# A change to a kernel

A Trainium2 kernel in raw Bass. Each change is traced through the code before it is run; then its result is given, and at the end why.

## The inputs

From the reference program:

~~~python
kernel_name = 'mk_adj_resnorm_d2_adj_r2_8524ec'
_drawn_inputs = setup_inputs
def setup_inputs(seed: int=0):
    np.random.seed(seed)
    _w = jnp.asarray
    def _rec_inputs():
        import jax
        import jax.numpy as jnp
        _gk = jax.random.key(seed)
        x = -0.0002928 + 1 * jax.random.normal(jax.random.fold_in(_gk, 1), (4096, 256), jnp.float32)
        _a = jax.random.bernoulli(jax.random.fold_in(_gk, 2), 0.00390625, (4096, 4096))
        _a = jnp.logical_or(_a, jnp.swapaxes(_a, -1, -2))
        _a = jnp.logical_or(_a, jnp.eye(4096, dtype=bool))
        _af = _a.astype(jnp.float32)
        adj = _af
        return (x, adj)
    x, adj = _rec_inputs()
    def _L0_gnn_setup():
        import jax, jax.numpy as jnp
        import numpy as np
        N = 4096
        D_IN = 256
        D_OUT = 256
        NEG_BIG = -9000000000000000.0
        key = jax.random.key(seed)
        kx, ka, kw, kb, kn, ke = jax.random.split(key, 6)
        x = jax.random.normal(kx, (N, D_IN), dtype=jnp.float32)
        adj = (jax.random.uniform(ka, (N, N)) > 0.9).astype(jnp.float32)
        stdv = 1.0 / np.sqrt(D_OUT)
        weight = jax.random.uniform(kw, (D_IN, D_OUT), minval=-stdv, maxval=stdv, dtype=jnp.float32)
        bias = jax.random.uniform(kb, (D_OUT,), minval=-stdv, maxval=stdv, dtype=jnp.float32)
        node_w = jax.random.uniform(kn, (D_IN, 1), minval=-1.0, maxval=1.0, dtype=jnp.float32)
        stdv_e = 1.0 / np.sqrt(D_IN)
        edge_w = jax.random.uniform(ke, (D_IN, D_IN), minval=-stdv_e, maxval=stdv_e, dtype=jnp.float32)
        return {'x': x, 'adj': adj, 'weight': weight, 'bias': bias, 'node_w': node_w, 'edge_w': edge_w}
    _L0_gnn_all = _L0_gnn_setup()
    _L0_gnn_in = {k: v for k, v in _L0_gnn_all.items() if k in ('weight', 'bias', 'node_w', 'edge_w')}
    del _L0_gnn_all
    def _L1_gnn_setup():
        import jax, jax.numpy as jnp
        import numpy as np
        N, NIN, NOUT = (4096, 256, 256)
        key = jax.random.key(seed)
        k1, k2, k3 = jax.random.split(key, 3)
        H = jax.random.normal(k1, (N, NIN), dtype=jnp.float32)
        adj_matrix = jax.random.uniform(k2, (N, N), dtype=jnp.float32)
        W = jax.random.normal(k3, (NOUT, NIN), dtype=jnp.float32) / np.sqrt(NIN)
        b = jnp.zeros((NOUT,), dtype=jnp.float32)
        return {'H': H, 'adj_matrix': adj_matrix, 'W': W, 'b': b}
    _L1_gnn_all = _L1_gnn_setup()
    _L1_gnn_in = {k: v for k, v in _L1_gnn_all.items() if k in ('W', 'b')}
    del _L1_gnn_all
    return {'x': x, 'adj': adj, 'L0_gnn_weight': _L0_gnn_in['weight'], 'L0_gnn_bias': _L0_gnn_in['bias'], 'L0_gnn_node_w': _L0_gnn_in['node_w'], 'L0_gnn_edge_w': _L0_gnn_in['edge_w'], 'L1_gnn_W': _L1_gnn_in['W'], 'L1_gnn_b': _L1_gnn_in['b']}
def setup_inputs(seed=0):
    import zlib
    import numpy as np
    out = dict(_drawn_inputs(seed))
    spreads = {'L1_gnn_b': (0.0, 0.1)}
    factors = {'L0_gnn_weight': 108.49, 'L0_gnn_node_w': 62.425}
    for name, (base, spread) in spreads.items():
        noise = np.random.default_rng([zlib.crc32(name.encode()), seed]).standard_normal(out[name].shape)
        drawn = base * np.exp(spread * noise) if base else spread * noise
        out[name] = jnp.asarray(drawn.astype(out[name].dtype))
    for name, factor in factors.items():
        out[name] = (out[name] * factor).astype(out[name].dtype)
    return out
~~~

## The kernel

This version passes the check below. Parts that the changes do not touch are left out, as marked.

~~~python
from contextlib import ExitStack
import concourse.bass as bass
from concourse import mybir
P = 128
ALU = mybir.AluOpType
ACT = mybir.ActivationFunctionType
AX = mybir.AxisListType
F32 = mybir.dt.float32
I32 = mybir.dt.int32
F16 = mybir.dt.float16
BF16 = mybir.dt.bfloat16
RMAX = bass.bass_isa.ReduceOp.max
RADD = bass.bass_isa.ReduceOp.add
NEG_BIG = -9000000000000000.0
EPS = 1e-5
RSQRT_SEED = 0x5F3759DF
RSQRT_STEPS = 3
P_SCALE = 4096.0
G_SCALE = 2048.0
def rows(t, i):
    return t[:, bass.ds(i, 1), :].rearrange("p a d -> p (a d)")
def split_path(nc, flag, adj16, x, adj, w0, b0, node_w, edge_w, w1, b1, out):
    N, D = x.shape
    NB = N // P
    KD = D // P
    CH = 512
    C = N // CH
    TJ = CH // P
    HALF = N // 2
    HC = HALF // CH
    WC = 2 * CH
    W = N // WC
    TW = WC // P
    GR = CH // P
    NG = NB // GR
    with ExitStack() as ctx:
        def sb(name, shape, dt=F32):
            return ctx.enter_context(nc.sbuf_tensor("s_" + name, shape, dt))
        def psum(name, shape, dt=F32):
            return ctx.enter_context(nc.psum_tensor("s_" + name, shape, dt))
        def sem(name):
            return ctx.enter_context(nc.semaphore("s_" + name))
        hT = sb("hT", [P, 2, KD, N], F16)
        sup = sb("sup", [P, NB, 2 * D], F16)
        x1 = sb("x1", [P, NB, D])
        A = sb("A", [P, 2, HALF])
        A16 = sb("A16", [P, 2, N], F16)
        M = sb("M", [P, 2, N])
        colsum = sb("colsum", [P, N], F16)
        negs = sb("negs", [P, 2, CH], BF16)
        PH = sb("PH", [P, 4, CH], F16)
        PL = sb("PL", [P, 4, CH], F16)
        AT = [PH[:, 2 * i:2 * i + 2, :].rearrange("p a n -> p (a n)") for i in range(2)] + \
             [PL[:, 2 * i:2 * i + 2, :].rearrange("p a n -> p (a n)") for i in range(2)]
        hI = sb("hI", [P, 2, 2, KD, P], F16)
        edge_sb = sb("edge_sb", [P, KD, D])
        w0n = sb("w0n", [P, KD, D + 1])
        w1T = sb("w1T", [P, KD, D])
        b0_sb = sb("b0_sb", [P, D])
        b1_sb = sb("b1_sb", [P, D])
        ident = sb("ident", [P, P])
        ident16 = sb("ident16", [P, P], F16)
        ones = sb("ones", [P, P])
        ones16 = sb("ones16", [P, 2], F16)
        unequal = sb("unequal", [P, NB * C])
        chunk_junk = sb("chunk_junk", [P, CH], F16)
        h_guard = sb("h_guard", [P, NG])
        sup_guard = sb("sup_guard", [P, NB])
        guard = sb("guard", [P, 6])
        logits = sb("logits", [P, NB])
        att = sb("att", [P, NB])
        small = sb("small", [P, 8])
# ... lines 73 to 78 left out
        nv = sb("nv", [P, NB])
        ny = sb("ny", [P, NB])
        nt = sb("nt", [P, NB])
        dinv = sb("dinv", [P, NB])
        dscaled = sb("dscaled", [P, NB])
        dunscaled = sb("dunscaled", [P, NB])
        scratch = sb("scratch", [P, 1])
        y = sb("y", [P, D])
        y2 = sb("y2", [P, D])
        hm = sb("hm", [P, D])
        hmT = sb("hmT", [P, KD, P])
        th = sb("th", [P, D])
        obuf = sb("obuf", [P, 2, D])
# ... lines 92 to 96 left out
        E = [E4[:, i * CH:(i + 1) * CH] for i in range(4)]
        EA, EB = E4[:, 0:2 * CH], E4[:, 2 * CH:4 * CH]
        T2 = psum("T2", [P, 2 * CH])
        T = [T2[:, i * CH:(i + 1) * CH] for i in range(2)]
        T16 = [t.bitcast(F16) for t in T]
        O = [psum(f"O{i}", [P, CH]) for i in range(2)]
        S4 = T + [o[:, :] for o in O]
        w_loaded = sem("w_loaded")
        x1_loaded = sem("x1_loaded")
        xg_loaded = [sem(f"xg_loaded{i}") for i in range(2)]
        a_loaded = [sem(f"a_loaded{i}") for i in range(2)]
        a16_stored = [sem(f"a16_stored{i}") for i in range(2)]
        a16_loaded = [sem(f"a16_loaded{i}") for i in range(2)]
        ident_zero = sem("ident_zero")
        consts = sem("consts")
        bias_ready = sem("bias_ready")
        bias_copied = sem("bias_copied")
# ... lines 114 to 120 left out
        h_split = sem("h_split")
# ... lines 122 to 129 left out
        a16_ready = sem("a16_ready")
        a_checked = sem("a_checked")
        a16_summed = sem("a16_summed")
        negs_ready = sem("negs_ready")
        e_ready = sem("e_ready")
        e_masked = sem("e_masked")
# ... lines 136 to 170 left out
        def _(sp):
            sp.dma_start(edge_sb[:, :, :], edge_w.rearrange("(k p) d -> p k d", p=P)).then_inc(w_loaded, 16)
            sp.dma_start(w0n[:, :, 0:D], w0.rearrange("(k p) d -> p k d", p=P)).then_inc(w_loaded, 16)
            sp.dma_start(w0n[:, :, D:D + 1], node_w.rearrange("(k p) d -> p k d", p=P),
                         allow_slow_non_contiguous=True).then_inc(w_loaded, 16)
            sp.dma_start(w1_sb[:, :, :], w1.rearrange("(k p) d -> p k d", p=P)).then_inc(w_loaded, 16)
            sp.dma_start(b0_row[:, :], b0.rearrange("(a d) -> a d", a=1)).then_inc(w_loaded, 16)
            sp.dma_start(b1_row[:, :], b1.rearrange("(a d) -> a d", a=1)).then_inc(w_loaded, 16)
            for g in range(2):
                sp.dma_start(xg[g], x_groups[g]).then_inc(xg_loaded[g], 16)
            with sp.Fori(2, NG - 1, 2) as g0:
                for b in range(2):
                    g = g0 + b
                    sp.wait_ge(xt_ready, g - 1)
                    sp.dma_start(xg[b], x_groups[bass.ds(g, 1)].rearrange("a p r d -> (a p) r d")
                                 ).then_inc(xg_loaded[b], 16)
            sp.dma_start(x1[:, :, :], x_rows).then_inc(x1_loaded, 16)
            sp.wait_ge(xt_ready, NG)
            for h in range(2):
                sp.dma_start(A[:, h, :], adj_halves[0, h]).then_inc(a_loaded[h], 16)
            for h in range(2):
                sp.wait_ge(a_checked, HC * (h + 1))
                sp.dma_start(A[:, h, :], adj_halves[1, h]).then_inc(a_loaded[h], 16)
            with sp.Fori(0, NB - 3, 2) as i0:
                for b in range(2):
                    i = i0 + b
                    for h in range(2):
                        sp.wait_ge(a_checked, C * (i + 1) + HC * (h + 1))
                        sp.dma_start(A[:, h, :], adj_halves[bass.ds(i + 2, 1), h].rearrange("a p n -> (a p) n")
                                     ).then_inc(a_loaded[h], 16)
                    sp.wait_ge(a16_ready, C * (i + 1))
                    sp.dma_start(adj16_rows[bass.ds(i, 1)].rearrange("a p n -> (a p) n"), A16[:, b, :]
                                 ).then_inc(a16_stored[b], 16)
            for b in range(2):
                sp.wait_ge(a16_ready, C * (NB - 1 + b))
                sp.dma_start(adj16_rows[NB - 2 + b], A16[:, b, :]).then_inc(a16_stored[b], 16)
            for b in range(2):
                sp.wait_ge(a16_stored[b], 8 * NB)
                sp.wait_ge(negs_ready, C * NB)
                sp.wait_ge(a16_summed, NB)
            for b in range(2):
                sp.dma_start(A16[:, b, :], adj16_rows[b]).then_inc(a16_loaded[b], 16)
            with sp.Fori(0, NB - 3, 2) as j0:
                for b in range(2):
                    j = j0 + b
                    sp.wait_ge(at_ready, W * (j + 1))
                    sp.dma_start(A16[:, b, :], adj16_rows[bass.ds(j + 2, 1)].rearrange("a p n -> (a p) n")
                                 ).then_inc(a16_loaded[b], 16)
                    sp.wait_ge(y_ready, j + 1)
                    sp.dma_start(out_rows[bass.ds(j, 1)].rearrange("a p d -> (a p) d"), obuf[:, b, :]
                                 ).then_inc(stored[b], 16)
            for b in range(2):
# ... lines 223 to 227 left out
        def _(pe):
            pe.wait_ge(consts, 6)
            pe.wait_ge(w_loaded, 96)
            nc.tensor.matmul(O[0][:, 0:D], ones[0:1, :], b0_row[:, :], start=True, stop=True)
# ... lines 232 to 238 left out
            def transpose_group(g, b):
                pe.wait_ge(xg_loaded[b], 8 * (g - b) + 16)
                for k in range(KD):
                    for r in range(GR):
                        last = nc.tensor.transpose(EA[:, k * CH + r * P:k * CH + (r + 1) * P],
                                                   xg[b][:, r, k * P:(k + 1) * P], ident[:, :])
                last.then_inc(xt_ready, 1)
            def project_group(g, b, first=False):
                pe.wait_ge(xt_copied_act, g + 1)
                pe.wait_ge(xt_copied_dve, g + 1)
                if not first:
                    pe.wait_ge(h_split, g)
                for m in range(KD):
                    for k in range(KD):
# ... lines 253 to 262 left out
            def next_transpose(g, b):
                pe.wait_ge(xt_copied_act, g)
                pe.wait_ge(xt_copied_dve, g)
                transpose_group(g, b)
            transpose_group(0, 0)
            pe.wait_ge(bias_copied, 1)
            pe.wait_ge(wt_copied, 1)
            next_transpose(1, 1)
# ... lines 271 to 279 left out
            project_group(NG - 1, 1)
            def scores(i, b, first=False):
                pe.wait_ge(hi_staged, i + 1)
                for c in range(C):
                    if not (first and c < 4):
                        pe.wait_ge(e_masked, C * i + c - 3)
                    terms = [(k, s, m) for k in range(KD) for s, m in ((0, 0), (0, 1), (1, 0))]
                    for n, (k, s, m) in enumerate(terms):
                        last = nc.tensor.matmul(E[c % 4], hI[:, b, s, k, :], hT[:, m, k, c * CH:(c + 1) * CH],
                                                start=(n == 0), stop=(n == len(terms) - 1))
                    last.then_inc(e_ready, 1)
            def transpose_chunk(i, b, c, first=False):
                pe.wait_ge(p_ready, C * i + c + 1)
                if not (first and c < 2):
                    pe.wait_ge(t_split, C * i + c - 1)
                for t in range(TJ):
                    col = c * CH + t * P
                    last = nc.tensor.transpose(T[c % 2][:, t * P:(t + 1) * P], M[:, b, col:col + P], ident[:, :])
                last.then_inc(t_ready, 1)
            def product_chunk(i, b, c):
                pe.wait_ge(t_high, C * i + c + 1)
                pe.wait_ge(t_split, C * i + c + 1)
                for t in range(TJ):
                    j = c * TJ + t
                    nc.tensor.matmul(O[b][:, :], PH[:, c % 4, t * P:(t + 1) * P], sup[:, j, :],
                                     start=(j == 0), stop=False)
                    last = nc.tensor.matmul(O[b][:, 0:D], PL[:, c % 4, t * P:(t + 1) * P], sup[:, j, 0:D],
                                            start=False, stop=(j == NB - 1))
                last.then_inc(pv_done, 1)
            def attend(i, b, first=False):
                for c in range(C):
                    transpose_chunk(i, b, c, first)
                    if c == 1 and not first:
                        pe.wait_ge(o_read, i - 1)
                    if c > 0:
                        product_chunk(i, b, c - 1)
                product_chunk(i, b, C - 1)
            pe.wait_ge(h_split, NG)
            pe.wait_ge(sup_split, NG)
            scores(0, 0, first=True)
            scores(1, 1)
# ... lines 321 to 329 left out
            attend(NB - 1, 1)
            pe.wait_ge(a16_summed, NB)
            for t in range(NB):
                last = nc.tensor.matmul(E4[:, t:t + 1], colsum[:, t * P:(t + 1) * P], ones16[:, 0:1],
                                        start=True, stop=True)
            last.then_inc(deg_ready, 1)
            def transpose_adj(j, b, w, first=False):
                if w == 0:
                    pe.wait_ge(a16_loaded[b], 8 * (j - b) + 16)
                if not (first and w < 2):
                    pe.wait_ge(at_copied, W * j + w - 1)
                for t in range(TW):
                    col = w * WC + t * P
                    last = nc.tensor.transpose(T16[w % 2][:, t * P:(t + 1) * P], A16[:, b, col:col + P],
                                               ident16[:, :])
                last.then_inc(at_ready, 1)
            def aggregate_chunk(j, b, w, first=False):
                pe.wait_ge(at_copied, W * j + w + 1)
                if first:
                    pe.wait_ge(g_split, TW * (w + 1))
                for t in range(TW):
                    jj = w * TW + t
                    last = nc.tensor.matmul(O[b][:, :], AT[w % 4][:, t * P:(t + 1) * P], sup[:, jj, :],
                                            start=(jj == 0), stop=(jj == NB - 1))
                last.then_inc(ag_done, 1)
            def hm_transpose(j):
                pe.wait_ge(hm_ready, j + 1)
                for k in range(KD):
                    last = nc.tensor.transpose(E[0][:, k * P:(k + 1) * P], hm[:, k * P:(k + 1) * P], ident[:, :])
                last.then_inc(hmt_ready, 1)
            def hm_linear(j, first=False):
                pe.wait_ge(hmt_copied, j + 1)
                if not first:
                    pe.wait_ge(lin_biased, j)
                for k in range(KD):
                    last = nc.tensor.matmul(E[1][:, 0:D], hmT[:, k, :], w1T[:, k, :],
                                            start=(k == 0), stop=(k == KD - 1))
                last.then_inc(lin_ready, 1)
            def aggregate(j, b, first=False, second=False):
                for w in range(W):
                    transpose_adj(j, b, w, first)
                    if w == 1 and not (first or second):
                        pe.wait_ge(o2_read, j - 1)
                    if w > 0:
                        aggregate_chunk(j, b, w - 1, first)
                    if w == 2 and not first:
                        hm_transpose(j - 1)
                    if w == 3 and not first:
                        hm_linear(j - 1, first=second)
                aggregate_chunk(j, b, W - 1, first)
            pe.wait_ge(t_split, C * NB)
            pe.wait_ge(o_read, NB)
            aggregate(0, 0, first=True)
            aggregate(1, 1, second=True)
            with pe.Fori(2, NB - 1, 2) as j0:
                for b in range(2):
                    aggregate(j0 + b, b)
            hm_transpose(NB - 1)
            hm_linear(NB - 1)
        @block.gpsimd
        def _(pool):
            nc.gpsimd.memset(ident[:, :], 0.0).then_inc(ident_zero, 1)
            nc.gpsimd.memset(ident16[:, :], 0.0).then_inc(ident_zero, 1)
            nc.gpsimd.memset(ones[:, :], 1.0).then_inc(consts, 1)
            nc.gpsimd.memset(ones16[:, :], 1.0).then_inc(consts, 1)
            pool.wait_ge(ident_zero, 2)
            for m in (ident, ident16):
                nc.gpsimd.affine_select(out=m[:, :], in_=m[:, :], compare_op=ALU.not_equal, fill=1.0, base=0,
                                        pattern=[[-1, P]], channel_multiplier=1).then_inc(consts, 1)
            nc.gpsimd.memset(colsum[:, :], 0.0).then_inc(consts, 1)
            nc.gpsimd.memset(guard[:, :], 0.0).then_inc(consts, 1)
            pool.wait_ge(bias_copied, 1)
            pool.wait_ge(x1_loaded, 16)
            pool.wait_ge(h_split, NG)
            def stage(i, b):
                for s in range(2):
                    last = nc.gpsimd.tensor_copy(hI[:, b, s, :, :], hT[:, s, :, bass.ds(i * P, P)])
                last.then_inc(hi_staged, 1)
            def add_bias(i):
                nc.gpsimd.tensor_tensor(rows(x1, i), rows(x1, i), b0_sb[:, :], ALU.add).then_inc(x_biased, 1)
            def add_columns(i, b, first=False):
                pool.wait_ge(a16_ready, C * (i + 1))
                if not first:
                    pool.wait_ge(a16_summed, i)
                nc.gpsimd.tensor_tensor(colsum[:, :], colsum[:, :], A16[:, b, :], ALU.add).then_inc(a16_summed, 1)
            stage(0, 0)
            stage(1, 1)
            pool.wait_ge(node_dve, 1)
            nc.gpsimd.partition_all_reduce(small[:, 1:2], small[:, 0:1], P, RMAX).then_inc(node_pool, 1)
            pool.wait_ge(node_act, 1)
            nc.gpsimd.partition_all_reduce(small[:, 4:5], small[:, 3:4], P, RADD).then_inc(node_pool, 1)
            pool.wait_ge(consts, 6)
            add_bias(0)
            add_columns(0, 0, first=True)
            add_bias(1)
            add_columns(1, 1)
            with pool.Fori(2, NB - 1, 2) as i0:
                for b in range(2):
                    i = i0 + b
                    pool.wait_ge(e_ready, C * (i - 1))
                    stage(i, b)
                    add_bias(i)
                    add_columns(i, b)
            pool.wait_ge(bad_rows, 1)
            nc.gpsimd.partition_all_reduce(guard[:, 5:6], guard[:, 4:5], P, RMAX).then_inc(bad_all, 1)
        @block.scalar
        def _(act):
            act.wait_ge(bias_ready, 1)
            nc.scalar.copy(b0_sb[:, :], O[0][:, 0:D])
            nc.scalar.copy(b1_sb[:, :], O[1][:, 0:D]).then_inc(bias_copied, 1)
            act.wait_ge(wt_ready, 1)
            nc.scalar.copy(w1T[:, :, :], T[0].rearrange("p (k n) -> p k n", k=KD)).then_inc(wt_copied, 1)
            def copy_group(g, b, first=False):
                act.wait_ge(xt_ready, g + 1)
                if not first:
                    act.wait_ge(sup_ready, g - 1)
                nc.scalar.copy(xT[b][:, 0, :], EA[:, 0:CH]).then_inc(xt_copied_act, 1)
            def high_parts(g):
                act.wait_ge(h_ready, g + 1)
                nc.scalar.copy(hT[:, 0, :, bass.ds(g * CH, CH)], EB.rearrange("p (k n) -> p k n", k=KD)
                               ).then_inc(h_high, 1)
                act.wait_ge(sup_ready, g + 1)
                for r in range(GR):
                    last = nc.scalar.copy(rows(sup, g * GR + r)[:, 0:D], S4[r][:, 0:D])
                last.then_inc(sup_high, 1)
            copy_group(0, 0, first=True)
            copy_group(1, 1, first=True)
            with act.Fori(0, NG - 3, 2) as g0:
                for b in range(2):
                    high_parts(g0 + b)
                    copy_group(g0 + b + 2, b)
            high_parts(NG - 2)
            high_parts(NG - 1)
            act.wait_ge(node_dve, 2)
            nc.scalar.activation(att[:, :], logits[:, :], ACT.Exp, bias=small[:, 2:3], scale=1.0,
                                 accum_out=small[:, 3:4]).then_inc(node_act, 1)
            def exps(i, b, c):
                if c == 0:
                    act.wait_ge(negmax_ready, i + 1)
                nc.scalar.activation(M[:, b, c * CH:(c + 1) * CH], M[:, b, c * CH:(c + 1) * CH], ACT.Exp,
                                     bias=negmax[:, b:b + 1], scale=1.0,
                                     accum_out=chunksum[:, b, c:c + 1]).then_inc(p_ready, 1)
            def high_transposed(i, c, first=False):
                act.wait_ge(t_ready, C * i + c + 1)
                if not (first and c < 4):
                    act.wait_ge(pv_done, C * i + c - 3)
                nc.scalar.activation(PH[:, c % 4, :], T[c % 2], ACT.Copy, scale=P_SCALE).then_inc(t_high, 1)
            def attend(i, b, first=False, last=False):
                for c in range(C):
                    high_transposed(i, c, first)
                    if not last:
                        exps(i + 1, (b + 1) % 2, c)
            for c in range(C):
                exps(0, 0, c)
            attend(0, 0, first=True)
            attend(1, 1)
            with act.Fori(2, NB - 3, 2) as i0:
                for b in range(2):
                    attend(i0 + b, b)
            attend(NB - 2, 0)
            attend(NB - 1, 1, last=True)
            act.wait_ge(d_ready, 1)
            act.wait_ge(row_done, NB)
            with act.Fori(0, NB, 1) as j:
                nc.scalar.activation(rows(sup, j)[:, 0:D], rows(x1, j), ACT.Copy, scale=dscaled[:, bass.ds(j, 1)]
                                     ).then_inc(g_high, 1)
            def copy_adj(j, w, first=False):
                act.wait_ge(at_ready, W * j + w + 1)
                if not first:
                    act.wait_ge(ag_done, W * j + w - 3)
                nc.scalar.copy(AT[w % 4], T16[w % 2]).then_inc(at_copied, 1)
            def copy_hmT(j):
                act.wait_ge(hmt_ready, j + 1)
                nc.scalar.copy(hmT[:, :, :], E[0][:, 0:D].rearrange("p (k n) -> p k n", k=KD)
                               ).then_inc(hmt_copied, 1)
            def tanh(j):
                act.wait_ge(lin_biased, j + 1)
                nc.scalar.activation(th[:, :], th[:, :], ACT.Tanh).then_inc(tanh_done, 1)
            def aggregate(j, first=False):
                for w in range(W):
                    copy_adj(j, w, first)
                    if w == 2 and not first:
                        copy_hmT(j - 1)
                if not first:
                    tanh(j - 1)
            aggregate(0, first=True)
            with act.Fori(1, NB, 1) as j:
                aggregate(j)
            copy_hmT(NB - 1)
            tanh(NB - 1)
        @block.vector
        def _(dve):
            links = [0]
            def link(ins):
                links[0] = links[0] + 1
                ins.then_inc(dve_chain, 1)
                dve.wait_ge(dve_chain, links[0])
            def carry_wait():
                nc.vector.memset(scratch[:, :], 0.0)
            def rsqrt(v, r, t):
                link(nc.vector.tensor_scalar(r.bitcast(I32), v.bitcast(I32), -0.5, float(RSQRT_SEED),
                                             ALU.mult, ALU.add))
                for _ in range(RSQRT_STEPS):
                    link(nc.vector.scalar_tensor_tensor(out=t, in0=r, scalar=-0.5, in1=r, op0=ALU.mult,
                                                        op1=ALU.mult))
                    link(nc.vector.tensor_tensor(t, t, v, ALU.mult))
                    link(nc.vector.scalar_tensor_tensor(out=r, in0=t, scalar=1.5, in1=r, op0=ALU.add,
                                                        op1=ALU.mult))
            def copy_group(g, b, first=False):
                dve.wait_ge(xt_ready, g + 1)
                if not first:
                    dve.wait_ge(sup_ready, g - 1)
                nc.vector.tensor_copy(xT[b][:, 1, :], EA[:, CH:2 * CH]).then_inc(xt_copied_dve, 1)
            def low_parts(g):
                dve.wait_ge(h_high, g + 1)
                nc.vector.scalar_tensor_tensor(
                    out=hT[:, 1, :, bass.ds(g * CH, CH)], in0=EB.rearrange("p (k n) -> p k n", k=KD), scalar=1.0,
                    in1=hT[:, 0, :, bass.ds(g * CH, CH)], op0=ALU.mult, op1=ALU.subtract,
                    accum_out=h_guard[:, bass.ds(g, 1)]).then_inc(h_split, 1)
                dve.wait_ge(sup_high, g + 1)
                for r in range(GR):
                    j = g * GR + r
                    nc.vector.scalar_tensor_tensor(
                        out=rows(sup, j)[:, D:2 * D], in0=S4[r][:, 0:D], scalar=1.0, in1=rows(sup, j)[:, 0:D],
                        op0=ALU.mult, op1=ALU.subtract, accum_out=sup_guard[:, bass.ds(j, 1)])
                    last = nc.vector.tensor_copy(logits[:, bass.ds(j, 1)], S4[r][:, D:D + 1])
                last.then_inc(sup_split, 1)
            copy_group(0, 0, first=True)
            copy_group(1, 1, first=True)
            with dve.Fori(0, NG - 3, 2) as g0:
                for b in range(2):
                    low_parts(g0 + b)
                    copy_group(g0 + b + 2, b)
            low_parts(NG - 2)
            low_parts(NG - 1)
            dve.wait_ge(sup_split, NG)
            nc.vector.tensor_reduce(small[:, 0:1], logits[:, :], AX.X, ALU.max).then_inc(node_dve, 1)
            dve.wait_ge(node_pool, 1)
            nc.vector.tensor_scalar(small[:, 2:3], small[:, 1:2], -1.0, None, ALU.mult).then_inc(node_dve, 1)
            def zeros_and_ones(i, b, c):
                h = c // HC
                col = (c % HC) * CH
                if c % HC == 0:
                    dve.wait_ge(a_loaded[h], 16 * (i + 1))
                a, a16 = A[:, h, col:col + CH], A16[:, b, c * CH:(c + 1) * CH]
                nc.vector.tensor_scalar(a16, a, 0.0, None, ALU.is_gt).then_inc(a16_ready, 1)
                dve.wait_ge(a16_ready, C * i + c + 1)
                nc.vector.scalar_tensor_tensor(out=chunk_junk[:, :], in0=a, scalar=1.0, in1=a16, op0=ALU.mult,
                                               op1=ALU.not_equal, accum_out=unequal[:, bass.ds(i * C + c, 1)]
                                               ).then_inc(a_checked, 1)
            def free_a16(i, b):
                dve.wait_ge(a16_stored[b], 8 * (i - b))
                dve.wait_ge(a16_summed, i - 1)
            def mask_and_max(i, b, first=False):
                def mask(c):
                    nc.vector.tensor_scalar(negs[:, c % 2, :], A16[:, b, c * CH:(c + 1) * CH], 1.0, -NEG_BIG,
                                            ALU.subtract, ALU.mult).then_inc(negs_ready, 1)
                if not first:
                    dve.wait_ge(e_masked, C * i)
                dve.wait_ge(a16_ready, C * (i + 1))
                mask(0)
                for c in range(C):
                    dve.wait_ge(negs_ready, C * i + c + 1)
                    dve.wait_ge(e_ready, C * i + c + 1)
                    if not (first and c == 0):
                        dve.wait_ge(e_masked, C * i + c)
                    if c + 1 < C:
                        mask(c + 1)
                    else:
                        carry_wait()
                    nc.vector.tensor_tensor_reduce(
                        out=M[:, b, c * CH:(c + 1) * CH], in0=E[c % 4], in1=negs[:, c % 2, :], scale=1.0,
                        scalar=-3.0e38, op0=ALU.add, op1=ALU.max, accum_out=chunkmax[:, c:c + 1]
                    ).then_inc(e_masked, 1)
                dve.wait_ge(e_masked, C * i + C)
                nc.vector.tensor_reduce(negmax[:, b:b + 1], chunkmax[:, :], AX.X, ALU.max, negate=True
                                        ).then_inc(negmax_ready, 1)
            def low_transposed(i, c, first=False):
                dve.wait_ge(t_high, C * i + c + 1)
                if not (first and c < 4):
                    dve.wait_ge(pv_done, C * i + c - 3)
                nc.vector.scalar_tensor_tensor(out=PL[:, c % 4, :], in0=T[c % 2], scalar=P_SCALE,
                                               in1=PH[:, c % 4, :], op0=ALU.mult, op1=ALU.subtract
                                               ).then_inc(t_split, 1)
            def normalise(dst):
                link(nc.vector.bn_stats(stats[:, :], y[:, :]))
                carry_wait()
                link(nc.vector.bn_aggr(meanvar[:, :], stats[:, :]))
                link(nc.vector.tensor_scalar(nv[:, 0:1], meanvar[:, 1:2], EPS, None, ALU.add))
                rsqrt(nv[:, 0:1], ny[:, 0:1], nt[:, 0:1])
                return nc.vector.tensor_scalar(dst, y[:, :], meanvar[:, 0:1], ny[:, 0:1], ALU.subtract, ALU.mult)
            def finish_first(i, b, first=False):
                if not first:
                    dve.wait_ge(row_done, i)
                link(nc.vector.tensor_reduce(rowscale[:, 0:1], chunksum[:, b, :], AX.X, ALU.add))
                link(nc.vector.tensor_scalar(rowscale[:, 3:4], negmax[:, b:b + 1], -0.5 * NEG_BIG, 1.0 / P_SCALE,
                                             ALU.is_lt, ALU.mult))
                link(nc.vector.reciprocal(rowscale[:, 1:2], rowscale[:, 0:1]))
                link(nc.vector.scalar_tensor_tensor(out=rowscale[:, 2:3], in0=rowscale[:, 1:2],
                                                    scalar=rowscale[:, 3:4], in1=att[:, bass.ds(i, 1)],
                                                    op0=ALU.mult, op1=ALU.mult))
                dve.wait_ge(pv_done, C * (i + 1))
                dve.wait_ge(x_biased, i + 1)
                link(nc.vector.scalar_tensor_tensor(out=y2[:, :], in0=O[b][:, D:2 * D], scalar=rowscale[:, 2:3],
                                                    in1=rows(x1, i), op0=ALU.mult, op1=ALU.add))
                nc.vector.scalar_tensor_tensor(out=y[:, :], in0=O[b][:, 0:D], scalar=rowscale[:, 2:3],
                                               in1=y2[:, :], op0=ALU.mult, op1=ALU.add).then_inc(o_read, 1)
                dve.wait_ge(o_read, i + 1)
                normalise(rows(x1, i)).then_inc(row_done, 1)
            for c in range(C):
                zeros_and_ones(0, 0, c)
            for c in range(C):
                zeros_and_ones(1, 1, c)
            mask_and_max(0, 0, first=True)
            dve.wait_ge(node_pool, 2)
            link(nc.vector.reciprocal(small[:, 5:6], small[:, 4:5]))
            link(nc.vector.tensor_scalar(att[:, :], att[:, :], small[:, 5:6], None, ALU.mult))
            def step(i, b, first=False, ahead=True):
                mask_and_max(i + 1, (b + 1) % 2)
                if ahead:
                    free_a16(i + 2, b)
                for c in range(C):
                    low_transposed(i, c, first)
                    if ahead:
                        zeros_and_ones(i + 2, b, c)
                finish_first(i, b, first)
            step(0, 0, first=True)
            before = links[0]
            step(1, 1)
            per_step = links[0] - before
            with dve.Fori(2, NB - 3, 2) as i0:
# ... lines 661 to 663 left out
            links[0] = before + per_step * (NB - 3)
            step(NB - 2, 0, ahead=False)
            for c in range(C):
                low_transposed(NB - 1, c)
            finish_first(NB - 1, 1)
            dve.wait_ge(row_done, NB)
            dve.wait_ge(deg_ready, 1)
            link(nc.vector.tensor_scalar(nv[:, :], E4[:, 0:NB], 1.0, None, ALU.add))
            rsqrt(nv[:, :], dinv[:, :], nt[:, :])
            nc.vector.tensor_scalar(dscaled[:, :], dinv[:, :], G_SCALE, None, ALU.mult).then_inc(d_ready, 1)
            link(nc.vector.tensor_scalar(dunscaled[:, :], dinv[:, :], 1.0 / G_SCALE, None, ALU.mult))
            with dve.Fori(0, NB, 1) as j:
                dve.wait_ge(g_high, j + 1)
                nc.vector.scalar_tensor_tensor(out=rows(sup, j)[:, D:2 * D], in0=rows(x1, j),
                                               scalar=dscaled[:, bass.ds(j, 1)], in1=rows(sup, j)[:, 0:D],
                                               op0=ALU.mult, op1=ALU.subtract).then_inc(g_split, 1)
            dve.wait_ge(a_checked, C * NB)
            link(nc.vector.tensor_reduce(guard[:, 0:1], unequal[:, :], AX.X, ALU.max))
            link(nc.vector.tensor_reduce(guard[:, 1:2], h_guard[:, :], AX.X, ALU.add))
            link(nc.vector.tensor_reduce(guard[:, 2:3], sup_guard[:, :], AX.X, ALU.add))
            link(nc.vector.tensor_tensor(guard[:, 3:4], guard[:, 1:2], guard[:, 2:3], ALU.add))
            link(nc.vector.tensor_scalar(guard[:, 3:4], guard[:, 3:4], 0.0, 0.0, ALU.mult, ALU.is_equal))
            link(nc.vector.tensor_scalar(guard[:, 0:1], guard[:, 0:1], 0.0, 1.0, ALU.is_gt, ALU.add))
            nc.vector.tensor_tensor(guard[:, 4:5], guard[:, 0:1], guard[:, 3:4], ALU.subtract).then_inc(bad_rows, 1)
            def scale_rows(j, b, first=False):
                dve.wait_ge(ag_done, W * (j + 1))
                if not first:
                    dve.wait_ge(y_ready, j)
                link(nc.vector.scalar_tensor_tensor(out=y2[:, :], in0=rows(x1, j),
                                                    scalar=dscaled[:, bass.ds(j, 1)], in1=O[b][:, 0:D],
                                                    op0=ALU.mult, op1=ALU.add))
                nc.vector.tensor_tensor(y[:, :], y2[:, :], O[b][:, D:2 * D], ALU.add).then_inc(o2_read, 1)
                dve.wait_ge(o2_read, j + 1)
                nc.vector.tensor_scalar(hm[:, :], y[:, :], dunscaled[:, bass.ds(j, 1)], None, ALU.mult
                                        ).then_inc(hm_ready, 1)
            def tail(j, b, first=False):
                dve.wait_ge(lin_ready, j + 1)
                nc.vector.tensor_tensor(th[:, :], E[1][:, 0:D], b1_sb[:, :], ALU.add).then_inc(lin_biased, 1)
                dve.wait_ge(tanh_done, j + 1)
                if not first:
                    dve.wait_ge(stored[b], 8 * (j - b))
                link(nc.vector.tensor_tensor(y[:, :], th[:, :], rows(x1, j), ALU.add))
                normalise(obuf[:, b, :]).then_inc(y_ready, 1)
# ... lines 707 to 720 left out
def build(nc, x, adj, w0, b0, node_w, edge_w, w1, b1, out):
    adj16 = nc.dram_tensor("adj16", adj.shape, F16).ap()
    with nc.sbuf_tensor("flag", [P, 1], I32) as flag:
        split_path(nc, flag, adj16, x, adj, w0, b0, node_w, edge_w, w1, b1, out)
_INS = ['x', 'adj', 'L0_gnn_weight', 'L0_gnn_bias', 'L0_gnn_node_w', 'L0_gnn_edge_w', 'L1_gnn_W', 'L1_gnn_b']
_OUTS = [((4096, 256), 'float32')]
def kernel(**inputs):
# ... lines 728 to 733 left out
    for name in _INS:
        a = _np.ascontiguousarray(inputs[name])
        arrays[f"in_{name}_dram"] = a
        args.append(nc.dram_tensor(f"in_{name}_dram", a.shape, _mybir.dt.from_np(a.dtype), kind="ExternalInput").ap())
    for i, (shape, dtype) in enumerate(_OUTS):
        dt = _mybir.dt.from_np(_np.dtype(dtype))
        args.append(nc.dram_tensor(f"out_{i}_dram", shape, dt, kind="ExternalOutput").ap())
# ... lines 741 to 745 left out
~~~

## The check

Each version is built for the chip and then run in the instruction-level simulator with its race detector on. The run must end, and the outputs must be finite and agree with the reference within bounds. A version can fail by a data race, a semaphore race, a deadlock, NaN or inf, wrong values, a read of memory that it has not written, or a refusal by the build. The simulator fills memory that was never written with NaN and refuses most reads of bytes that still belong to an earlier tile.

## Change 1, to the kernel above

~~~diff
--- before.py
+++ after.py
@@ -31,6 +31,7 @@
     WC = 2 * CH
     W = N // WC
     TW = WC // P
+    NM = 3
     GR = CH // P
     NG = NB // GR
     with ExitStack() as ctx:
@@ -47,7 +48,7 @@
         A16 = sb("A16", [P, 2, N], F16)
         M = sb("M", [P, 2, N])
         colsum = sb("colsum", [P, N], F16)
-        negs = sb("negs", [P, 2, CH], BF16)
+        negs = sb("negs", [P, NM, CH], BF16)
         PH = sb("PH", [P, 4, CH], F16)
         PL = sb("PL", [P, 4, CH], F16)
         AT = [PH[:, 2 * i:2 * i + 2, :].rearrange("p a n -> p (a n)") for i in range(2)] + \
@@ -63,7 +64,7 @@
         ones = sb("ones", [P, P])
         ones16 = sb("ones16", [P, 2], F16)
         unequal = sb("unequal", [P, NB * C])
-        chunk_junk = sb("chunk_junk", [P, CH], F16)
+        junk = sb("junk", [P, 2, CH], F16)
         h_guard = sb("h_guard", [P, NG])
         sup_guard = sb("sup_guard", [P, NB])
         guard = sb("guard", [P, 6])
@@ -82,7 +83,7 @@
         dinv = sb("dinv", [P, NB])
         dscaled = sb("dscaled", [P, NB])
         dunscaled = sb("dunscaled", [P, NB])
-        scratch = sb("scratch", [P, 1])
+        scratch = sb("scratch", [P, C + 1])
         y = sb("y", [P, D])
         y2 = sb("y2", [P, D])
         hm = sb("hm", [P, D])
@@ -190,11 +191,13 @@
                 sp.dma_start(A[:, h, :], adj_halves[0, h]).then_inc(a_loaded[h], 16)
             for h in range(2):
                 sp.wait_ge(a_checked, HC * (h + 1))
+                sp.wait_ge(a16_ready, HC * (h + 1))
                 sp.dma_start(A[:, h, :], adj_halves[1, h]).then_inc(a_loaded[h], 16)
             with sp.Fori(0, NB - 3, 2) as i0:
                 for b in range(2):
                     i = i0 + b
                     for h in range(2):
+                        sp.wait_ge(a16_ready, C * (i + 1) + HC * (h + 1))
                         sp.wait_ge(a_checked, C * (i + 1) + HC * (h + 1))
                         sp.dma_start(A[:, h, :], adj_halves[bass.ds(i + 2, 1), h].rearrange("a p n -> (a p) n")
                                      ).then_inc(a_loaded[h], 16)
@@ -398,27 +401,38 @@
                                         pattern=[[-1, P]], channel_multiplier=1).then_inc(consts, 1)
             nc.gpsimd.memset(colsum[:, :], 0.0).then_inc(consts, 1)
             nc.gpsimd.memset(guard[:, :], 0.0).then_inc(consts, 1)
-            pool.wait_ge(bias_copied, 1)
-            pool.wait_ge(x1_loaded, 16)
-            pool.wait_ge(h_split, NG)
             def stage(i, b):
                 for s in range(2):
                     last = nc.gpsimd.tensor_copy(hI[:, b, s, :, :], hT[:, s, :, bass.ds(i * P, P)])
                 last.then_inc(hi_staged, 1)
             def add_bias(i):
                 nc.gpsimd.tensor_tensor(rows(x1, i), rows(x1, i), b0_sb[:, :], ALU.add).then_inc(x_biased, 1)
+            def convert(i, b, first=False):
+                if not first:
+                    pool.wait_ge(a16_stored[b], 8 * (i - b))
+                    pool.wait_ge(negs_ready, C * (i - 1))
+                    pool.wait_ge(a16_summed, i - 1)
+                for h in range(2):
+                    pool.wait_ge(a_loaded[h], 16 * (i + 1))
+                    nc.gpsimd.tensor_tensor(A16[:, b, h * HALF:(h + 1) * HALF], A[:, h, :], A[:, h, :], ALU.mult
+                                            ).then_inc(a16_ready, HC)
             def add_columns(i, b, first=False):
                 pool.wait_ge(a16_ready, C * (i + 1))
                 if not first:
                     pool.wait_ge(a16_summed, i)
                 nc.gpsimd.tensor_tensor(colsum[:, :], colsum[:, :], A16[:, b, :], ALU.add).then_inc(a16_summed, 1)
+            pool.wait_ge(consts, 6)
+            convert(0, 0, first=True)
+            pool.wait_ge(h_split, NG)
             stage(0, 0)
             stage(1, 1)
             pool.wait_ge(node_dve, 1)
             nc.gpsimd.partition_all_reduce(small[:, 1:2], small[:, 0:1], P, RMAX).then_inc(node_pool, 1)
             pool.wait_ge(node_act, 1)
             nc.gpsimd.partition_all_reduce(small[:, 4:5], small[:, 3:4], P, RADD).then_inc(node_pool, 1)
-            pool.wait_ge(consts, 6)
+            convert(1, 1, first=True)
+            pool.wait_ge(bias_copied, 1)
+            pool.wait_ge(x1_loaded, 16)
             add_bias(0)
             add_columns(0, 0, first=True)
             add_bias(1)
@@ -428,6 +442,7 @@
                     i = i0 + b
                     pool.wait_ge(e_ready, C * (i - 1))
                     stage(i, b)
+                    convert(i, b)
                     add_bias(i)
                     add_columns(i, b)
             pool.wait_ge(bad_rows, 1)
@@ -463,6 +478,15 @@
             act.wait_ge(node_dve, 2)
             nc.scalar.activation(att[:, :], logits[:, :], ACT.Exp, bias=small[:, 2:3], scale=1.0,
                                  accum_out=small[:, 3:4]).then_inc(node_act, 1)
+            def mask(i, b, c):
+                nc.scalar.activation(negs[:, c % NM, :], A16[:, b, c * CH:(c + 1) * CH], ACT.Copy,
+                                     bias=NEG_BIG, scale=-NEG_BIG).then_inc(negs_ready, 1)
+            def masks(i, b, first=False):
+                act.wait_ge(a16_ready, C * (i + 1))
+                for c in range(C):
+                    if not (first and c < NM):
+                        act.wait_ge(e_masked, C * i + c - NM + 1)
+                    mask(i, b, c)
             def exps(i, b, c):
                 if c == 0:
                     act.wait_ge(negmax_ready, i + 1)
@@ -475,10 +499,13 @@
                     act.wait_ge(pv_done, C * i + c - 3)
                 nc.scalar.activation(PH[:, c % 4, :], T[c % 2], ACT.Copy, scale=P_SCALE).then_inc(t_high, 1)
             def attend(i, b, first=False, last=False):
+                if not last:
+                    masks(i + 1, (b + 1) % 2)
                 for c in range(C):
                     high_transposed(i, c, first)
                     if not last:
                         exps(i + 1, (b + 1) % 2, c)
+            masks(0, 0, first=True)
             for c in range(C):
                 exps(0, 0, c)
             attend(0, 0, first=True)
@@ -524,8 +551,8 @@
                 links[0] = links[0] + 1
                 ins.then_inc(dve_chain, 1)
                 dve.wait_ge(dve_chain, links[0])
-            def carry_wait():
-                nc.vector.memset(scratch[:, :], 0.0)
+            def carry_wait(n):
+                nc.vector.memset(scratch[:, n:n + 1], 0.0)
             def rsqrt(v, r, t):
                 link(nc.vector.tensor_scalar(r.bitcast(I32), v.bitcast(I32), -0.5, float(RSQRT_SEED),
                                              ALU.mult, ALU.add))
@@ -566,39 +593,24 @@
             nc.vector.tensor_reduce(small[:, 0:1], logits[:, :], AX.X, ALU.max).then_inc(node_dve, 1)
             dve.wait_ge(node_pool, 1)
             nc.vector.tensor_scalar(small[:, 2:3], small[:, 1:2], -1.0, None, ALU.mult).then_inc(node_dve, 1)
-            def zeros_and_ones(i, b, c):
+            def check(i, c, first=False):
                 h = c // HC
                 col = (c % HC) * CH
                 if c % HC == 0:
                     dve.wait_ge(a_loaded[h], 16 * (i + 1))
-                a, a16 = A[:, h, col:col + CH], A16[:, b, c * CH:(c + 1) * CH]
-                nc.vector.tensor_scalar(a16, a, 0.0, None, ALU.is_gt).then_inc(a16_ready, 1)
-                dve.wait_ge(a16_ready, C * i + c + 1)
-                nc.vector.scalar_tensor_tensor(out=chunk_junk[:, :], in0=a, scalar=1.0, in1=a16, op0=ALU.mult,
-                                               op1=ALU.not_equal, accum_out=unequal[:, bass.ds(i * C + c, 1)]
-                                               ).then_inc(a_checked, 1)
-            def free_a16(i, b):
-                dve.wait_ge(a16_stored[b], 8 * (i - b))
-                dve.wait_ge(a16_summed, i - 1)
+                a = A[:, h, col:col + CH]
+                if not (first and c < 2):
+                    dve.wait_ge(a_checked, C * i + c - 1)
+                nc.vector.scalar_tensor_tensor(
+                    out=junk[:, c % 2, :], in0=a, scalar=1.0, in1=a, op0=ALU.is_equal, op1=ALU.not_equal,
+                    accum_out=unequal[:, bass.ds(i * C + c, 1)]).then_inc(a_checked, 1)
             def mask_and_max(i, b, first=False):
-                def mask(c):
-                    nc.vector.tensor_scalar(negs[:, c % 2, :], A16[:, b, c * CH:(c + 1) * CH], 1.0, -NEG_BIG,
-                                            ALU.subtract, ALU.mult).then_inc(negs_ready, 1)
-                if not first:
-                    dve.wait_ge(e_masked, C * i)
-                dve.wait_ge(a16_ready, C * (i + 1))
-                mask(0)
                 for c in range(C):
                     dve.wait_ge(negs_ready, C * i + c + 1)
                     dve.wait_ge(e_ready, C * i + c + 1)
-                    if not (first and c == 0):
-                        dve.wait_ge(e_masked, C * i + c)
-                    if c + 1 < C:
-                        mask(c + 1)
-                    else:
-                        carry_wait()
+                    carry_wait(c)
                     nc.vector.tensor_tensor_reduce(
-                        out=M[:, b, c * CH:(c + 1) * CH], in0=E[c % 4], in1=negs[:, c % 2, :], scale=1.0,
+                        out=M[:, b, c * CH:(c + 1) * CH], in0=E[c % 4], in1=negs[:, c % NM, :], scale=1.0,
                         scalar=-3.0e38, op0=ALU.add, op1=ALU.max, accum_out=chunkmax[:, c:c + 1]
                     ).then_inc(e_masked, 1)
                 dve.wait_ge(e_masked, C * i + C)
@@ -613,7 +625,7 @@
                                                ).then_inc(t_split, 1)
             def normalise(dst):
                 link(nc.vector.bn_stats(stats[:, :], y[:, :]))
-                carry_wait()
+                carry_wait(C)
                 link(nc.vector.bn_aggr(meanvar[:, :], stats[:, :]))
                 link(nc.vector.tensor_scalar(nv[:, 0:1], meanvar[:, 1:2], EPS, None, ALU.add))
                 rsqrt(nv[:, 0:1], ny[:, 0:1], nt[:, 0:1])
@@ -636,22 +648,19 @@
                                                in1=y2[:, :], op0=ALU.mult, op1=ALU.add).then_inc(o_read, 1)
                 dve.wait_ge(o_read, i + 1)
                 normalise(rows(x1, i)).then_inc(row_done, 1)
-            for c in range(C):
-                zeros_and_ones(0, 0, c)
-            for c in range(C):
-                zeros_and_ones(1, 1, c)
+            for i in range(2):
+                for c in range(C):
+                    check(i, c, first=(i == 0))
             mask_and_max(0, 0, first=True)
             dve.wait_ge(node_pool, 2)
             link(nc.vector.reciprocal(small[:, 5:6], small[:, 4:5]))
             link(nc.vector.tensor_scalar(att[:, :], att[:, :], small[:, 5:6], None, ALU.mult))
             def step(i, b, first=False, ahead=True):
                 mask_and_max(i + 1, (b + 1) % 2)
-                if ahead:
-                    free_a16(i + 2, b)
                 for c in range(C):
                     low_transposed(i, c, first)
                     if ahead:
-                        zeros_and_ones(i + 2, b, c)
+                        check(i + 2, c)
                 finish_first(i, b, first)
             step(0, 0, first=True)
             before = links[0]
~~~

### Trace

1. Hunks, with NB = 32, C = 8, HC = 4, CH = 512, HALF = 2048.
- `NM = 3`; `negs` gets 3 slots; `chunk_junk` becomes `junk` [P, 2, CH]; `scratch` gets 9 columns.
- SP: waits on `a16_ready` before each reload of `A[:, h, :]`.
- Pool: the waits on `bias_copied`, `x1_loaded`, `h_split`, `consts` move; new `convert` writes `A16 = A * A` and ends in `.then_inc(a16_ready, HC)`.
- ACT: new `mask`/`masks` write `negs`, increment `negs_ready`, wait on `a16_ready` and `e_masked`; called before the loop of `attend`.
- DVE: `carry_wait(n)`; `zeros_and_ones` becomes `check`; `free_a16`, the DVE `mask` and its `e_masked` waits go.

2. Space. In KiB per partition: hT 32, sup 32, x1 32, A 16, A16 16, M 32, colsum 8, negs 3, PH+PL 8, hI 2, edge_sb 2, w0n 2, w1T 2, b0/b1 2, ident/ones 1.25, unequal 1, junk 2, y/y2/hm/hmT/th 5, obuf 2: about 200. Growth is 1024 + 1024 + 32 bytes. Lines 73 to 78 and 92 to 96 are left out, so the total cannot be formed. The printed part is some 8 KiB under the roughly 208 usable that the Trainium skill, "SBUF — State Buffer", gives.

3. Operands and values. `convert` has SBUF operands only. For entries 0 or 1, `A * A` equals the old `is_gt`. `mask` gives `9e15 * a - 9e15`: 0 or NEG_BIG, as before. `check` gives `(a == 1) != a`, zero for 0 and 1. The Trainium skill does not say whether the builder takes a non-zero immediate bias on Copy or a compute increment of 4; its overview names 1 for compute semaphores. Both stay open.

4. Reload of `A`. Readers are now Pool and DVE. Row 1, half h, waits `a_checked` and `a16_ready` at 4, then 8; `convert(0)` raises `a16_ready` to 4 and 8. Loop i = 0 loads row 2 after 12 and 16, given by `convert(1)` and `check(1)`. The last trip, i = 29, loads row 31 after 244 and 248. Both readers are covered; the single incrementer ends at 256 = `C * NB`.

5. Overwrite of `A16[:, b]` by `convert(i)`. Readers of row i-2: the store (`a16_stored[b] >= 8*(i-b)`, 16 at i = 2), ACT (`negs_ready >= 8*(i-1)`, all masks of row i-2), `add_columns` (`a16_summed >= i-1`). All three are waited on. `convert(1)` writes slot 1 for the first time.

6. `negs` slots inside a row. Chunk c overwrites the slot of chunk c-3, whose reader raises `e_masked` to `8i+c-2`; the wait is `C*i + c - NM + 1`, the same. Closed within a row.

7. Across rows the slot is `c % 3`, and 8 is no multiple of 3. Slots of a row: 0,1,2,0,1,2,0,1. Row 1, c = 0 writes slot 0 after `e_masked >= 6`, which covers row 0 chunks 0 to 5; slot 0 was last filled for chunk 6, whose reader gives 7. Likewise c = 1 waits 7 and needs 8. Does another line close it? `masks(1)` follows `exps(0, 0, 0)`, which holds `act.wait_ge(negmax_ready, i + 1)`, and that increment follows `dve.wait_ge(e_masked, C * i + C)`. So ACT has seen `e_masked` at 8. In general `masks(i+1)` follows `exps(i, …, 0)` from the previous `attend`. Closed.

8. Deadlock from moving `masks(i+1)` ahead of `high_transposed(i, …)`. It needs `e_masked` to `8(i+1)+5` from `mask_and_max(i+1)`, first in `step(i)`, which needs `scores(i+1)` on PE. The PE order lies in lines 321 to 329, left out. `mask_and_max(i+1)` precedes `low_transposed(i)` on DVE, so `scores(i+1)` must finish before PE needs `t_split` of row i; ACT's new order asks no more. `masks(i+1)` needs `convert(i+1)`, which needs `e_ready >= 8i` (`scores(i-1)`), masks of row i-1, the store of row i-1 and the load of row i+1, issued after `check(i)` in `step(i-2)`. On SP the store of row i follows the load of row i+2, which needs `convert(i+1)`, which needs the store of row i-1, one trip earlier. At the start `convert(1)` sits behind `node_act`, which precedes `masks(0)`. No cycle in the printed lines.

9. `junk`. `check` at count n = 8i+c waits `a_checked >= n-1`, the completion of count n-2, same slot `c % 2`. Closed. `unequal` columns are distinct.

10. `M` and `chunkmax` after the removed `e_masked` waits. `M[:, b]` of row i+1 overwrites row i-1, read by PE transposes and ACT; DVE passed `t_high` for all chunks of row i-1 and `pv_done >= 8i` in `step(i-1)`. `chunkmax` of row 1 overwrites columns that the `tensor_reduce` of row 0 reads. The removed waits did not name that reduce, but does anything order it? Chunk 0 of row 1 waits `negs_ready >= 9`, from ACT after `negmax_ready >= 1`. Closed for every row.

11. `scratch`. The memsets carry no increment, so they are covered only by later DVE completions; the Trainium skill, "PSUM — Partial Sum Buffer", calls the VectorE queue strict FIFO, and its vector page warns that consecutive unsynchronised ops are unsafe for a read-after-write. Formerly two memsets of column 0 had waits on DVE-incremented semaphores between them. Now neighbouring memsets hit different columns; column c is rewritten one row later, after `dve.wait_ge(e_masked, C * i + C)`, whose last increment comes from an instruction issued after all eight memsets. Column 8 is separated by `link` waits. Nothing reads `scratch`.

12. Neighbouring `tensor_tensor_reduce` calls write distinct `M` chunks and `chunkmax` columns, with a memset between. `E[c % 4]` is still guarded by `e_ready` and PE's `e_masked` wait.

13. Semaphores. Pool now waits on `a_loaded[h]` beside DVE. The next increment of `a_loaded[h]` is issued only after `a16_ready` and `a_checked` show both waits passed, so value `16*(i+1)` has one meaning. `a16_stored[b]`: the store of row i needs `convert(i)`, which follows the wait. Waits on `a16_ready` are all multiples of 4. `links` counts are unchanged, since no `link` was added or removed; lines 661 to 663 are left out and untouched, and `step` keeps its signature.

14. Moved Pool waits: `stage` follows `h_split`, `add_bias` follows `bias_copied` and `x1_loaded`, `add_columns` follows `consts >= 6`. The final reload of `A16` waits `negs_ready >= 256` and `a16_summed >= 32`; masks run for rows 0 to 31, reaching 256.

15. Weighing. No fault follows from the printed lines. The riskiest new access is the write of `negs` slots 0 and 1 at a row boundary, where the local wait is one short and `act.wait_ge(negmax_ready, i + 1)` closes it. Open points are the unseen space and the builder's handling of the Copy bias and the increment of 4. The forecast is a pass, with refusal by the build the likeliest alternative.

Verdict before the run: it passes the check (chance of passing: 62 in 100).

### Result

The version passed the check.

## Why change 1 passed

A near version failed with a data race:

~~~text
RaceCondition: Single-core race (core 0)
WRITE(s_junk) without proper synchronization with prior op WRITE(s_junk) which is DVE instruction #83, but this WRITE is only synchronized with DVE instructions through #81.
Prior Instruction I-2975 : DVE TensorScalarPtr wait:S[s_a_loaded0]>=16 out=[dt.float16@s_junk_set:[[1024, 128], [1, 512]], dt.float32@s_unequal_set:[[256, 128], [1, 1]]] in=[dt.float32@s_A_set:[[4096, 128], [1, 512]], 1, dt.float32@s_A_set:[[4096, 128], [1, 512]]] op0=AluOpType.is_equal reverse0=False op1=AluOpType.not_equal reverse1=False apply_transpose=False is_tensor_scalar_addr=False is_scalar_tensor_tensor=True is_tensor_tensor_scan=False negate_second_output=False 
[cut]
~~~

From that version to this one (the hunks that bear on the fault; 9 others are left out):

~~~diff
--- before.py
+++ after.py
@@ -594,5 +594,5 @@
             dve.wait_ge(node_pool, 1)
             nc.vector.tensor_scalar(small[:, 2:3], small[:, 1:2], -1.0, None, ALU.mult).then_inc(node_dve, 1)
-            def check(i, c):
+            def check(i, c, first=False):
                 h = c // HC
                 col = (c % HC) * CH
@@ -600,14 +600,14 @@
                     dve.wait_ge(a_loaded[h], 16 * (i + 1))
                 a = A[:, h, col:col + CH]
-                ins = nc.vector.scalar_tensor_tensor(
+                if not (first and c < 2):
+                    dve.wait_ge(a_checked, C * i + c - 1)
+                nc.vector.scalar_tensor_tensor(
                     out=junk[:, c % 2, :], in0=a, scalar=1.0, in1=a, op0=ALU.is_equal, op1=ALU.not_equal,
-                    accum_out=unequal[:, bass.ds(i * C + c, 1)])
-                if c % HC == HC - 1:
-                    ins.then_inc(a_checked, 1)
+                    accum_out=unequal[:, bass.ds(i * C + c, 1)]).then_inc(a_checked, 1)
             def mask_and_max(i, b, first=False):
                 for c in range(C):
                     dve.wait_ge(negs_ready, C * i + c + 1)
                     dve.wait_ge(e_ready, C * i + c + 1)
-                    carry_wait()
+                    carry_wait(c)
                     nc.vector.tensor_tensor_reduce(
                         out=M[:, b, c * CH:(c + 1) * CH], in0=E[c % 4], in1=negs[:, c % NM, :], scale=1.0,
~~~

The easiest place to break was the new two-slot buffer `junk`. `check` writes `junk[:, c % 2, :]` on the vector engine for every chunk, so chunk c rewrites the slot of chunk c − 2. The message gives the rule for the vector engine: a write must be synchronised with the earlier write of the same bytes, even when both are on that engine.

In the near version `check` had no wait on `a_checked` and incremented it only under `if c % HC == HC - 1`. The prior instruction carries `wait:S[s_a_loaded0]>=16`, so it is chunk 0 of row 0. The later write is cut from the message and is likely chunk 2, the next user of slot 0.

The passing version increments `a_checked` on every chunk and holds `dve.wait_ge(a_checked, C * i + c - 1)`. At count n = 8i + c, the value n − 1 means that checks 0 to n − 2 have completed, and n − 2 last wrote the slot. For row 0, chunk 2 waits for 1, which is chunk 0's increment. Only chunks 0 and 1 of row 0 skip the wait, and they are first writes.

In the original kernel the wait on `a16_ready` between two writes of `chunk_junk` did this job. Nothing reads `junk`, and the simulator pass settles nothing about the chip.

The trace in hindsight. Step 9 decided it, with the right count for `junk`, although step 15 ranked `negs` as the riskiest access.

The run settles the doubts of steps 2 and 3: the build found space, took `bias=NEG_BIG` on Copy and took the increment of `HC`. Step 8 rested on the left-out PE order and step 13 on the left-out loop body; the run ended without deadlock. Step 10 closed the `chunkmax` reuse through `negmax_ready` and `negs_ready`, and step 7 closed the `negs` row boundary through `negmax_ready`; the detector accepted both. The near version still called `carry_wait()` with no column, but its message reports only the race on `junk`, so whether a shared `scratch` column (step 11) would have raced is not shown.

To carry over. When a change splits a chain of vector instructions and removes the waits between them, check every buffer that is rewritten in rotation, discarded outputs included. Each rewrite needs a semaphore wait whose value covers the completion of the last writer of that slot, or an explicit drain after that writer.
